# Score scratch traffic in the attention phase: each tile's write and read-back split into two interleaved DMAs, with the sync queue's waits regrouped

A Trainium2 kernel in raw Bass, reviewed for correctness before it was run.

## The reference

~~~python
import numpy as np
import jax
import jax.numpy as jnp
def _softmax(x, axis=-1):
    return jax.nn.softmax(x, axis=axis)
def _gelu(x):
    return jax.nn.gelu(x, approximate=True)
def _silu(x):
    return jax.nn.silu(x)
def _sigmoid(x):
    return jax.nn.sigmoid(x)
def _layernorm(x, axis=-1, eps=1e-05):
    m = jnp.mean(x, axis=axis, keepdims=True)
    v = jnp.var(x, axis=axis, keepdims=True)
    return (x - m) / jnp.sqrt(v + eps)
def _scatter_add(tgt, idx, src, axis=0):
    return tgt.at[idx].add(src)
def _segment_sum(src, seg, n):
    return jax.ops.segment_sum(src, seg, n)
kernel_name = 'mk_macaron_d1_jaxref_r4_95fe4b'
def setup_inputs(seed: int=0):
    np.random.seed(seed)
    _w = jnp.asarray
    def _L0_attn_setup():
        import jax, jax.numpy as jnp
        import numpy as np
        import math
        D = 256
        H = 16
        DH = D // H
        def sinusoidal_pe(length, d):
            pos = jnp.arange(length, dtype=jnp.float32)[:, None]
            div = jnp.exp(jnp.arange(0, d, 2, dtype=jnp.float32) * (-math.log(10000.0) / d))
            ang = pos * div
            return jnp.stack([jnp.sin(ang), jnp.cos(ang)], axis=-1).reshape(length, d)
        def _relative_shift(pos_score):
            B, Hh, S1, S2 = pos_score.shape
            padded = jnp.concatenate([jnp.zeros((B, Hh, S1, 1), pos_score.dtype), pos_score], axis=-1)
            padded = padded.reshape(B, Hh, S2 + 1, S1)
            return padded[:, :, 1:].reshape(B, Hh, S1, S2)
        key = jax.random.key(seed)
        ks = jax.random.split(key, 12)
        s = 0.02
        x = jax.random.normal(ks[0], (2, 512, D), dtype=jnp.float32)
        return {'x': x, 'ln_g': jnp.ones((D,), jnp.float32), 'ln_b': jnp.zeros((D,), jnp.float32), 'Wq': jax.random.normal(ks[1], (D, D), jnp.float32) * s, 'bq': jnp.zeros((D,), jnp.float32), 'Wk': jax.random.normal(ks[2], (D, D), jnp.float32) * s, 'bk': jnp.zeros((D,), jnp.float32), 'Wv': jax.random.normal(ks[3], (D, D), jnp.float32) * s, 'bv': jnp.zeros((D,), jnp.float32), 'Wp': jax.random.normal(ks[4], (D, D), jnp.float32) * s, 'Wo': jax.random.normal(ks[5], (D, D), jnp.float32) * s, 'bo': jnp.zeros((D,), jnp.float32), 'u_bias': jax.random.normal(ks[6], (H, DH), jnp.float32) * 0.05, 'v_bias': jax.random.normal(ks[7], (H, DH), jnp.float32) * 0.05}
    _L0_attn_in = _L0_attn_setup()
    def _L0_ffn_setup():
        import jax, jax.numpy as jnp
        import numpy as np
        D_MODEL = 256
        key = jax.random.key(seed)
        k_x, k_w, k_a1, k_a2 = jax.random.split(key, 4)
        x = jax.random.normal(k_x, (4, 512, D_MODEL), dtype=jnp.float32)
        weight = jax.random.normal(k_w, (D_MODEL, D_MODEL), dtype=jnp.float32) * 0.02
        aux_weight1 = jax.random.normal(k_a1, (D_MODEL, D_MODEL), dtype=jnp.float32) * 0.02
        aux_weight2 = jax.random.normal(k_a2, (D_MODEL, D_MODEL), dtype=jnp.float32) * 0.02
        bias = jnp.zeros((D_MODEL,), dtype=jnp.float32)
        return {'x': x, 'weight': weight, 'aux_weight1': aux_weight1, 'aux_weight2': aux_weight2, 'bias': bias}
    _L0_ffn_in = _L0_ffn_setup()
    _d = {'L0_attn_x': _L0_attn_in['x'], 'L0_attn_ln_g': _L0_attn_in['ln_g'], 'L0_attn_ln_b': _L0_attn_in['ln_b'], 'L0_attn_Wq': _L0_attn_in['Wq'], 'L0_attn_bq': _L0_attn_in['bq'], 'L0_attn_Wk': _L0_attn_in['Wk'], 'L0_attn_bk': _L0_attn_in['bk'], 'L0_attn_Wv': _L0_attn_in['Wv'], 'L0_attn_bv': _L0_attn_in['bv'], 'L0_attn_Wp': _L0_attn_in['Wp'], 'L0_attn_Wo': _L0_attn_in['Wo'], 'L0_attn_bo': _L0_attn_in['bo'], 'L0_attn_u_bias': _L0_attn_in['u_bias'], 'L0_attn_v_bias': _L0_attn_in['v_bias'], 'L0_ffn_weight': _L0_ffn_in['weight'], 'L0_ffn_aux_weight1': _L0_ffn_in['aux_weight1'], 'L0_ffn_aux_weight2': _L0_ffn_in['aux_weight2'], 'L0_ffn_bias': _L0_ffn_in['bias']}
    _x0 = _d['L0_attn_x']
    _d['L0_attn_x'] = jax.random.normal(jax.random.fold_in(jax.random.key(seed), 1), (8, 1024, 256), dtype=_x0.dtype)
    del _x0
    return _d
def reference(L0_attn_x, L0_attn_ln_g, L0_attn_ln_b, L0_attn_Wq, L0_attn_bq, L0_attn_Wk, L0_attn_bk, L0_attn_Wv, L0_attn_bv, L0_attn_Wp, L0_attn_Wo, L0_attn_bo, L0_attn_u_bias, L0_attn_v_bias, L0_ffn_weight, L0_ffn_aux_weight1, L0_ffn_aux_weight2, L0_ffn_bias):
    def _L0_attn_ref(x, ln_g, ln_b, Wq, bq, Wk, bk, Wv, bv, Wp, Wo, bo, u_bias, v_bias):
        import jax, jax.numpy as jnp
        import numpy as np
        import math
        D = 256
        H = 16
        DH = D // H
        def sinusoidal_pe(length, d):
            pos = jnp.arange(length, dtype=jnp.float32)[:, None]
            div = jnp.exp(jnp.arange(0, d, 2, dtype=jnp.float32) * (-math.log(10000.0) / d))
            ang = pos * div
            return jnp.stack([jnp.sin(ang), jnp.cos(ang)], axis=-1).reshape(length, d)
        def _relative_shift(pos_score):
            B, Hh, S1, S2 = pos_score.shape
            padded = jnp.concatenate([jnp.zeros((B, Hh, S1, 1), pos_score.dtype), pos_score], axis=-1)
            padded = padded.reshape(B, Hh, S2 + 1, S1)
            return padded[:, :, 1:].reshape(B, Hh, S1, S2)
        B, S, Dm = x.shape
        dh = Dm // H
        scale = dh ** (-0.5)
        pe = sinusoidal_pe(S, Dm)
        mu = jnp.mean(x, axis=-1, keepdims=True)
        var = jnp.var(x, axis=-1, keepdims=True)
        xn = (x - mu) / jnp.sqrt(var + 1e-05) * ln_g + ln_b
        q = (xn @ Wq + bq).reshape(B, S, H, dh)
        k = (xn @ Wk + bk).reshape(B, S, H, dh)
        v = (xn @ Wv + bv).reshape(B, S, H, dh)
        p = (pe @ Wp).reshape(S, H, dh)
        content = jnp.einsum('bihd,bjhd->bhij', q + u_bias, k)
        pos = jnp.einsum('bihd,jhd->bhij', q + v_bias, p)
        pos = _relative_shift(pos)
        attn = jax.nn.softmax((content + pos) * scale, axis=-1)
        head = jnp.einsum('bhij,bjhd->bihd', attn, v).reshape(B, S, Dm)
        return head @ Wo + bo
    def _L0_ffn_ref(x, weight, aux_weight1, aux_weight2, bias):
        import jax, jax.numpy as jnp
        import numpy as np
        D_MODEL = 256
        h = jnp.einsum('btc,cd->btd', x, weight)
        h = jnp.einsum('btc,cd->btd', h, aux_weight1)
        h = jnp.einsum('btc,cd->btd', h, aux_weight2)
        return jnp.tanh(h + bias)
    x = L0_attn_x
    x = x + 0.5 * _L0_ffn_ref(_layernorm(x, axis=-1), L0_ffn_weight, L0_ffn_aux_weight1, L0_ffn_aux_weight2, L0_ffn_bias)
    x = x + _L0_attn_ref(_layernorm(x, axis=-1), L0_attn_ln_g, L0_attn_ln_b, L0_attn_Wq, L0_attn_bq, L0_attn_Wk, L0_attn_bk, L0_attn_Wv, L0_attn_bv, L0_attn_Wp, L0_attn_Wo, L0_attn_bo, L0_attn_u_bias, L0_attn_v_bias)
    x = x + 0.5 * _L0_ffn_ref(_layernorm(x, axis=-1), L0_ffn_weight, L0_ffn_aux_weight1, L0_ffn_aux_weight2, L0_ffn_bias)
    return x
_drawn_inputs = setup_inputs
def setup_inputs(seed=0):
    import zlib
    import numpy as np
    out = dict(_drawn_inputs(seed))
    spreads = {'L0_attn_ln_g': (1.0, 0.6),
     'L0_attn_ln_b': (0.0, 0.723),
     'L0_attn_bq': (0.0, 0.8),
     'L0_attn_bk': (0.0, 2.0),
     'L0_attn_bv': (0.0, 0.303),
     'L0_attn_bo': (0.0, 0.1),
     'L0_ffn_bias': (0.0, 0.1)}
    factors = {'L0_attn_Wq': 8.0,
     'L0_attn_Wk': 8.0,
     'L0_attn_Wv': 4.387,
     'L0_attn_Wp': 8.0,
     'L0_attn_u_bias': 8.0,
     'L0_attn_v_bias': 8.0}
    for name, (base, spread) in spreads.items():
        noise = np.random.default_rng([zlib.crc32(name.encode()), seed]).standard_normal(out[name].shape)
        drawn = base * np.exp(spread * noise) if base else spread * noise
        out[name] = jnp.asarray(drawn.astype(out[name].dtype))
    for name, factor in factors.items():
        out[name] = (out[name] * factor).astype(out[name].dtype)
    return out
~~~

## The kernel before

This version passed the check below.

Parts that the change does not touch are left out, as marked.

~~~python
from contextlib import ExitStack
import concourse.bass as bass
from concourse import mybir
F32 = mybir.dt.float32
ALU = mybir.AluOpType
ACT = mybir.ActivationFunctionType
P = 128
B, S, D, H = 8, 1024, 256, 16
DH = D // H
C = D // P
EPS = 1e-5
SCALE = DH ** -0.5
STRIP = 32
GAPS = 4
HALF = S // 2
TILES = S // P
UNITS = H * B
NT = UNITS * TILES
BODY = 2 * TILES
LEAD = 8
READ_LAG = 4
RING = 8
PITCH = S + 1
QUAD = 4
VW = 32
GROUP = 4
ROWS = GROUP * P
GROUPS = B * S // ROWS
HEAD_RING, X1_RING, X2_RING = 3, 4, 5
X_RING = 5
BIAS_LOADS, VECTOR_LOADS = 4, 14
QK_STORES = 5 * C
def at_once(eng, sem, value):
    eng.wait_ge(sem, value)
    eng.nop(nofuse=True)
def broadcast_groups(row, n=GROUP):
    return row.unsqueeze(1).to_broadcast([P, n, D])
def row_stats(eng, src, stats):
    for t in range(GROUP):
        ins = eng.bn_stats(stats[:, t, :], src[:, t, :])
    return ins
def row_moments(eng, stats, moments):
    for t in range(GROUP):
        ins = eng.bn_aggr(moments[:, t, :], stats[:, t, :])
    return ins
def normal_rows(eng, src, moments, scale, out):
    for t in range(GROUP):
        ins = eng.tensor_scalar(out[:, t, :], src[:, t, :], moments[:, t, 0:1], scale[:, t:t + 1],
                                ALU.subtract, ALU.mult)
    return ins
def turn_rows(eng, bank0, src, ident):
    for c in range(C):
        for t in range(GROUP):
            ins = eng.transpose(bank0[:, c, t * P:(t + 1) * P], src(t, c), ident[:, :])
    return ins
def rows_times(eng, banks, xT, w):
    for t in range(GROUP):
        for c in range(C):
            ins = eng.matmul(banks[:, t // 2, (t % 2) * D:(t % 2 + 1) * D],
                             xT[:, c, t * P:(t + 1) * P], w[:, c, :], start=(c == 0), stop=(c == C - 1))
    return ins
def front_phase(nc, keep, a):
    with ExitStack() as ctx:
        def sb(name, shape, dt=F32):
            return ctx.enter_context(nc.sbuf_tensor("fr_" + name, shape, dt))
        def ring(n, name, shape, dt=F32):
            return [sb(f"{name}{k}", shape, dt) for k in range(n)]
        def sem(name):
            return ctx.enter_context(nc.semaphore("fr_" + name))
        def sems(n, name):
            return [sem(f"{name}{k}") for k in range(n)]
        w_ffn, aux1, aux2 = (sb(n, [P, C, D]) for n in ("w_ffn", "aux1", "aux2"))
        wq_rows, wk_rows, wp_rows, w_pos = (sb(n, [P, C, D]) for n in ("wq_rows", "wk_rows", "wp_rows", "w_pos"))
        pe_T = sb("pe_T", [P, C, S])
        turned_w = sb("turned_w", [P, 2, C, D])
        aux12 = sb("aux12", [P, C, D])
        ln_b_rep = sb("ln_b_rep", [P, C, P])
        cols = sb("cols", [P, 6, C])
        bv_row = sb("bv_row", [P, D])
        bq_k = sb("bq_k", [P, 2, C])
        pos = sb("pos", [P, C, S])
        zeros = sb("zeros", [P, 2 * TILES])
        ffn_in, bias_in, vectors_in, pos_w_in, score_zero, pos_out, pos_keys_in = (
            sem(n) for n in ("ffn_in", "bias_in", "vectors_in", "pos_w_in", "score_zero", "pos_out", "pos_keys_in"))
        (qk_dealt, pos_dealt, pos_blank, w_turned, w_copied, aux_mm, aux_copied, w3_mm, w3_copied, zeroed, halved, ln_b_spread, bias_mm, bq_k_ready,
         qkv_scaled, pos_mm, pos_copied) = (
            sem(n) for n in ("qk_dealt", "pos_dealt", "pos_blank", "w_turned", "w_copied", "aux_mm", "aux_copied", "w3_mm", "w3_copied", "zeroed", "halved",
                             "ln_b_spread", "bias_mm", "bq_k_ready", "qkv_scaled", "pos_mm", "pos_copied"))
        LN_G, LN_B, BQ, BK, U, V = range(6)
        x = ring(X_RING, "x", [P, GROUP, D])
        x1, x1_bo, z1, z2, act_in = (ring(2, n, [P, GROUP, D]) for n in ("x1", "x1_bo", "z1", "z2", "act_in"))
        z1T, z2T = ring(2, "z1T", [P, C, ROWS]), ring(2, "z2T", [P, C, ROWS])
# ... lines 93 to 97 left out
        ps_a, ps_b = (ctx.enter_context(nc.psum_tensor(f"fr_ps_{n}", [P, 2, 512], F32)) for n in ("a", "b"))
        ps_qk = ctx.enter_context(nc.psum_tensor("fr_ps_qk", [P, 4, 512], F32))
# ... lines 100 to 104 left out
        (turned1, zT1, ffn, biased, tanhed, x1_ready, x1_bo_ready, turned2, zT2, qk_mm, q_copied, k_copied,
         v_mm, v_copied) = (
            sem(n) for n in ("turned1", "zT1", "ffn", "biased", "tanhed", "x1_ready", "x1_bo_ready", "turned2",
                             "zT2", "qk_mm", "q_copied", "k_copied", "v_mm", "v_copied"))
        rows = a["L0_attn_x"].rearrange("b (g t p) d -> p (b g) t d", p=P, t=GROUP)
        x1_rows = a["x1"].rearrange("(g t p) d -> p g t d", p=P, t=GROUP)
        value_rows = a["values"].rearrange("(b h) p n -> b p h n", b=B)
# ... lines 112 to 122 left out
        def _(sp):
            def load(g):
                sp.dma_start(x[g % X_RING][:, :, :], rows[:, g, :, :]).then_inc(x_in[g % X_RING], 16)
            load(0)
            for dst, src in ((w_ffn, "L0_ffn_weight"), (aux1, "L0_ffn_aux_weight1"), (aux2, "L0_ffn_aux_weight2")):
                sp.dma_start(dst[:, :, :], chunks(a[src])).then_inc(ffn_in, 16)
            load(1)
            sp.dma_start(wp_rows[:, :, :], chunks(a["L0_attn_Wp"])).then_inc(pos_w_in, 16)
# ... lines 131 to 135 left out
            with nc.allow_non_contiguous_dma(reason="the zero column"):
                sp.dma_start(a["scores"].rearrange("n (t p c) -> p (n t) c", p=P, c=PITCH)[:, :, 0], zeros[:, :])\
                    .then_inc(score_zero, 16)
            for g in steps:
                if g == 0:
                    sp.wait_ge(pos_copied, 1)
                    for c in range(C):
                        sp.dma_start(a["pos_rows"][:, c * DH // C:(c + 1) * DH // C, :], pos[:, c, :])\
                            .then_inc(pos_out, 16)
                if g == 3:
                    sp.wait_ge(pos_out, 16 * C)
                    sp.wait_ge(pos_blank, 1)
                    for n in range(2):
# ... lines 149 to 157 left out
                if real(g - 1):
# ... lines 159 to 164 left out
                    sp.wait_ge(q_copied, g)
                    for o, slot in ((0, b * H + 1), (1, b * H)):
                        for c in range(C):
                            for strip in (2 * o, 2 * o + 1):
                                sp.dma_start(a["queries"][slot:slot + H, strip, c * half:(c + 1) * half,
                                                          k * ROWS:(k + 1) * ROWS], qk[k][:, o, c, :])\
                                    .then_inc(qk_out[k], 16)
# ... lines 172 to 282 left out
        def _(act):
            act.dma_start(keep["ident"][:, :], a["ident"]).then_inc(ffn_in, 16)
            with nc.allow_non_contiguous_dma(reason="vectors of 256 by feature"):
                act.dma_start(cols[:, LN_B, :], by_feature(a["L0_attn_ln_b"])).then_inc(bias_in, 16)
                for w, src in ((keep["wv"], "L0_attn_Wv"), (wq_rows, "L0_attn_Wq"), (wk_rows, "L0_attn_Wk")):
                    act.dma_start(w[:, :, :], chunks(a[src])).then_inc(bias_in, 16)
                act.dma_start(cols[:, LN_G, :], by_feature(a["L0_attn_ln_g"])).then_inc(vectors_in, 16)
                act.dma_start(bv_row[:, :], a["L0_attn_bv"].partition_broadcast(P)).then_inc(vectors_in, 16)
# ... lines 291 to 296 left out
            act.dma_start(keep["wo"][:, :, :], chunks(a["L0_attn_Wo"])).then_inc(vectors_in, 16)
            for dst, src in ((keep["b_ffn"], "L0_ffn_bias"), (keep["bo"], "L0_attn_bo")):
                act.dma_start(dst[:, :], a[src].partition_broadcast(P)).then_inc(vectors_in, 16)
            act.dma_start(keep["fold"][:, :], a["fold"]).then_inc(vectors_in, 16)
            act.wait_ge(w_turned, 1)
# ... lines 302 to 305 left out
            for g in steps:
# ... lines 307 to 320 left out
                if real(g - 1):
# ... lines 322 to 325 left out
                    for o in range(2):
                        for f in range(C):
                            ins = act.activation(
                                qk[k][:, o, f, :].rearrange("p (t u g) -> p t g u", u=P // GAPS, g=GAPS),
                                ps_qk[:, f, :].rearrange("p (t g u) -> p t g u", u=P // GAPS, g=GAPS),
                                ACT.Identity, bias=keep["b_qk"][:, o, f:f + 1])
                    ins.then_inc(q_copied, 1)
# ... lines 333 to 345 left out
        def _(dve):
            def copy_keys(g):
# ... lines 348 to 351 left out
                for f in range(C):
                    ins = dve.tensor_scalar(qk[k][:, 2, f, :], ps_qk[:, 2 + f, :], keep["b_qk"][:, 2, f:f + 1], None,
                                            ALU.add)
                ins.then_inc(k_copied, 1)
            def statistics1(g):
                dve.wait_ge(x_in[g % X_RING], 16 * (g // X_RING + 1))
                row_stats(dve, x[g % X_RING], stats1[g % 2]).then_inc(stats1_ready, 1)
                at_once(dve, stats1_ready, g + 1)
                row_moments(dve, stats1[g % 2], moments1[g % 2]).then_inc(moments1_ready, 1)
                dve.wait_ge(moments1_ready, g + 1)
                dve.tensor_scalar(variance1[g % 2][:, :], moments1[g % 2][:, :, 1], EPS, None, ALU.add)\
                    .then_inc(variance1_ready, 1)
            def normalise1(g):
# ... lines 365 to 368 left out
            def add_bias(g):
                dve.wait_ge(ffn, g + 1)
                dve.tensor_tensor(act_in[g % 2][:, :, :], ps_b[:, :, :].rearrange("p a (t d) -> p (a t) d", d=D),
                                  broadcast_groups(keep["b_ffn"][:, :]), ALU.add).then_inc(biased, 1)
            def residual(g):
                dve.wait_ge(tanhed, g + 1)
                dve.scalar_tensor_tensor(x1[g % 2][:, :, :].rearrange("p t d -> p (t d)"),
                                         act_in[g % 2][:, :, :].rearrange("p t d -> p (t d)"), 0.5,
                                         x[g % X_RING][:, :, :].rearrange("p t d -> p (t d)"), ALU.mult, ALU.add)\
                    .then_inc(x1_ready, 1)
            def copy_values(g):
                b, k = g // 2, g % 2
                dve.wait_ge(v_mm, g + 1)
                if b > 1:
                    dve.wait_ge(v_out[b % 2], 16 * (b // 2))
                dst = values[b % 2][:, :].rearrange("p (h t d) -> p t h d", h=H, d=DH)
                dve.tensor_tensor(dst[:, k * GROUP:(k + 1) * GROUP, :, :],
                                  ps_a[:, :, :].rearrange("p a (t h d) -> p (a t) h d", h=H, d=DH),
                                  broadcast_groups(keep["bv"][:, :]).rearrange("p t (h d) -> p t h d", d=DH),
                                  ALU.add).then_inc(v_copied, 1)
            def statistics2(g):
                dve.wait_ge(x1_ready, g + 1)
                row_stats(dve, x1[g % 2], stats2[g % 2]).then_inc(stats2_ready, 1)
                at_once(dve, stats2_ready, g + 1)
                row_moments(dve, stats2[g % 2], moments2[g % 2]).then_inc(moments2_ready, 1)
                dve.wait_ge(moments2_ready, g + 1)
                dve.tensor_scalar(variance2[g % 2][:, :], moments2[g % 2][:, :, 1], 1.0 + EPS, EPS * EPS, ALU.mult,
                                  ALU.add).then_inc(variance2_ready, 1)
            def add_bo(g):
                if g > 1:
                    dve.wait_ge(x1_out[g % 2], 16 * (g // 2))
                dve.tensor_tensor(x1_bo[g % 2][:, :, :], x1[g % 2][:, :, :], broadcast_groups(keep["bo"][:, :]),
                                  ALU.add).then_inc(x1_bo_ready, 1)
            def normalise2(g):
                dve.wait_ge(scale2_ready, g + 1)
# ... lines 404 to 406 left out
            def spread_ln_b():
# ... lines 408 to 410 left out
                ins.then_inc(ln_b_spread, 1)
                for w, src in (("wq", wq_rows), ("wk", wk_rows)):
                    for kk in range(C):
                        ins = dve.tensor_copy(keep[w][:, kk, :].rearrange("p (c h d) -> p c h d", c=C, h=H),
                                              dealt(src[:, kk, :]))
                ins.then_inc(qk_dealt, 1)
            def biases():
                dve.wait_ge(bias_mm, 1)
                dve.wait_ge(vectors_in, 16 * VECTOR_LOADS)
                dve.tensor_tensor(keep["bv"][:, :], ps_b[:, 0, 0:D], bv_row[:, :], ALU.add)
                dve.tensor_tensor(bq_k[:, :, :].rearrange("p i c -> p (i c)"), ps_b[:, 1, 0:4],
                                  cols[:, BQ:BK + 1, :].rearrange("p i c -> p (i c)"), ALU.add).then_inc(bq_k_ready, 1)
                dve.wait_ge(bq_k_ready, 1)
                dve.tensor_tensor(keep["b_qk"][:, 0, :], bq_k[:, 0, :], cols[:, U, :], ALU.add)
                dve.tensor_tensor(keep["b_qk"][:, 1, :], bq_k[:, 0, :], cols[:, V, :], ALU.add)
                dve.tensor_copy(keep["b_qk"][:, 2, :], bq_k[:, 1, :])
                for w in ("wq", "wk", "wv"):
# ... lines 428 to 436 left out
                if g == -2:
                    biases()
                if real(g - 1):
                    copy_keys(g - 1)
                if real(g + 4):
                    statistics1(g + 4)
                if real(g + 2):
                    add_bias(g + 2)
                if real(g + 4):
                    normalise1(g + 4)
                if real(g + 2):
                    residual(g + 2)
                if real(g - 1):
                    copy_values(g - 1)
                if real(g + 2):
                    statistics2(g + 2)
                    add_bo(g + 2)
                    normalise2(g + 2)
        @block.gpsimd
        def _(pool):
            pool.memset(keep["pos_keys"][P // 2:P, :], 0.0).then_inc(pos_blank, 1)
            pool.wait_ge(halved, 1)
            pool.wait_ge(pos_blank, 1)
            for g in steps:
                if real(g + 4):
                    pool.wait_ge(variance1_ready, g + 5)
                    pool.tensor_tensor(scale1[g % 2][:, :], variance1[g % 2][:, :], keep["minus_half"][:, :], ALU.pow)\
                        .then_inc(scale1_ready, 1)
                if real(g + 2):
                    pool.wait_ge(variance2_ready, g + 3)
                    pool.tensor_tensor(scale2[g % 2][:, :], variance2[g % 2][:, :], keep["minus_half"][:, :], ALU.pow)\
                        .then_inc(scale2_ready, 1)
def attention_phase(nc, keep, a):
    with ExitStack() as ctx:
        def sb(name, shape, dt=F32):
            return ctx.enter_context(nc.sbuf_tensor("at_" + name, shape, dt))
        def psum(name, shape):
            return ctx.enter_context(nc.psum_tensor("at_" + name, shape, F32))
        def sem(name):
            return ctx.enter_context(nc.semaphore("at_" + name))
        def sems(name, n):
            return [sem(f"{name}{k}") for k in range(n)]
        pos_out = sb("pos_out", [P, RING, S])
        pos_in = sb("pos_in", [P, RING, S])
        neg_max = sb("neg_max", [P, RING])
        prob = [sb(f"prob{k}", [P, TILES, QUAD * P]) for k in range(2)]
        left = [sb(f"left{k}", [P, S]) for k in range(2)]
        right = [sb(f"right{k}", [P, HALF]) for k in range(2)]
        v_in = [sb(f"v_in{k}", [P, P]) for k in range(2)]
        v_aug = [sb(f"v_aug{k}", [P, TILES, VW]) for k in range(2)]
        head_T = sb("head_T", [P, P])
        inverse = sb("inverse", [P, QUAD])
        head = [sb(f"head{k}", [P, TILES * DH]) for k in range(2)]
        ps_pos, ps_con, ps_turn = (psum(n, [P, 2, 512]) for n in ("ps_pos", "ps_con", "ps_turn"))
        ps_pv, ps_head = psum("ps_pv", [P, P]), psum("ps_head", [P, QUAD, VW])
        written, read = sems("written", RING), sems("read", RING)
        q_in, k_in, vals_in, head_out = (sems(n, 2) for n in ("q_in", "k_in", "vals_in", "head_out"))
        first_in, p_ready = sem("first_in"), sem("p_ready")
        (pos_mm, pos_copied, con_mm, scored, shifted, turned, exped, pv_mm, pv_copied, head_mm, inverted,
         normed, v_ready, cleared, blanked) = (
            sem(n) for n in ("pos_mm", "pos_copied", "con_mm", "scored", "shifted", "turned", "exped",
                             "pv_mm", "pv_copied", "head_mm", "inverted", "normed", "v_ready", "cleared", "blanked"))
        class Tile:
            def __init__(self, r, t):
                self.r, self.t = r, t
                self.unit_in_body, self.i = t // TILES, t % TILES
                self.slot, self.side = t % RING, self.unit_in_body % 2
            def count(self, each=1, add=0):
                return self.r * (BODY * each) + (self.t * each + add)
            def rounds(self, n, add=0):
                return self.r * (16 * BODY // n) + 16 * (self.t // n + add)
            def units(self, each=1, add=0):
                return self.r * (2 * each) + (self.unit_in_body * each + add)
            def quads(self, add=0):
                return self.r * (BODY // QUAD) + (self.t // QUAD + add)
            def real(self):
                return not isinstance(self.r, int) or 0 <= self.r * BODY + self.t < NT
            def last_unit(self):
                return isinstance(self.r, int) and self.r * 2 + self.unit_in_body == UNITS - 1
            def past(self, n):
                return not isinstance(self.r, int) or self.r * BODY + self.t - n >= 0
            def unit(self):
                return self.r * 2 + self.unit_in_body
        def rounds(eng, step):
            last = NT // BODY - 1
            for t in range(BODY):
                step(0, t)
            with eng.Fori(1, last) as r:
                for t in range(BODY):
                    step(r, t)
            for t in range(BODY + 12):
                step(last, t)
        score_dram = a["scores"]
        block = ctx.enter_context(nc.Block())
        @block.sync
        def _(sp):
            def load_queries(u):
                if u.past(BODY):
                    at_once(sp, con_mm, u.units(TILES, -TILES))
                at_once(sp, pos_mm, u.units(TILES))
                rows = 2 * STRIP if u.last_unit() else P
                sp.dma_start(left[u.side][0:rows:2, :],
                             a["queries"][u.unit() + 1].rearrange("s d m -> (s d) m")[0:rows // 2, :])\
                    .then_inc(q_in[u.side], 16)
            def load_keys(u):
                if u.past(BODY):
                    at_once(sp, con_mm, u.units(TILES, -TILES))
                sp.dma_start(right[u.side][0:2 * STRIP:2, :], a["keys"][u.unit()].rearrange("n d m -> (n d) m"))\
                    .then_inc(k_in[u.side], 16)
            def load_values(u):
                if u.past(BODY):
                    at_once(sp, v_ready, u.units(1, -1))
                sp.dma_start(v_in[u.side][:, :], a["values"][u.unit(), :, :]).then_inc(vals_in[u.side], 16)
            def write(w):
                at_once(sp, pos_copied, w.count(1, 1))
                dst = score_dram[w.side, w.i * P * PITCH:(w.i + 1) * P * PITCH]
                sp.dma_start(dst.rearrange("(g u c) -> u g c", g=GAPS, c=PITCH)[:, :, 1:], pos_out[:, w.slot, :])\
                    .then_inc(written[w.slot], 16)
            def read_back(t):
                if t.i == 0:
                    at_once(sp, written[t.slot], t.rounds(RING, 1))
                if t.i + 1 < TILES:
                    n = Tile(t.r, t.t + 1)
                    at_once(sp, written[n.slot], n.rounds(RING, 1))
                if t.past(RING):
                    at_once(sp, turned, t.count(2, 2 - 2 * RING))
                src = score_dram[t.side, (t.i * P + 1) * S:(t.i * P + 1 + P) * S]
                sp.dma_start(pos_in[:, t.slot, :], src.rearrange("(g u c) -> u g c", g=GAPS, c=S))\
                    .then_inc(read[t.slot], 16)
            def store_head(t):
                at_once(sp, normed, t.units(2, 2))
                sp.dma_start(a["heads"][t.unit(), :, :].rearrange("(g u) n -> u g n", g=GAPS), head[t.side][:, :])\
                    .then_inc(head_out[t.side], 16)
            def step(r, t):
                w = Tile(r, t + LEAD)
                if w.real():
                    write(w)
                back = Tile(r, t + LEAD - READ_LAG)
                if back.real():
                    read_back(back)
                for at, load in ((0, load_queries), (1, load_keys), (2, load_values)):
                    if t % TILES == at and Tile(r, t - at + TILES).real():
                        load(Tile(r, t - at + TILES))
                done = Tile(r, t - TILES)
                if t % TILES == 7 and done.real():
                    store_head(done)
            sp.wait_ge(blanked, 1)
            sp.dma_start(left[1][2 * STRIP:P:2, :], a["queries"][0].rearrange("s d m -> (s d) m")[STRIP:2 * STRIP, :])\
                .then_inc(first_in, 16)
            load_queries(Tile(0, 0))
            load_keys(Tile(0, 0))
            load_values(Tile(0, 0))
            for w in range(LEAD):
                write(Tile(0, w))
                if w >= READ_LAG:
                    read_back(Tile(0, w - READ_LAG))
            rounds(sp, step)
            for k in range(2):
                sp.wait_ge(head_out[k], 16 * UNITS // 2)
        @block.tensor
        def _(pe):
            def strips(t, side, first, banks, signal):
                for n in range(2):
                    rows = slice(first + STRIP * n, first + STRIP * (n + 1))
                    ins = pe.matmul(banks[:, n, :], left[side][rows, t.i * P:(t.i + 1) * P],
                                    right[side][rows, :], start=True, stop=True)
                ins.then_inc(signal, 1)
            def content_room(t):
                if t.i == 0:
                    pe.wait_ge(q_in[t.side], t.r * 16 + 16)
                    pe.wait_ge(k_in[t.side], t.r * 16 + 16)
                if t.past(1):
                    pe.wait_ge(scored, t.count())
            def positional_room(t):
                if t.i == 0:
                    pe.wait_ge(p_ready, t.units(1, 1))
                if t.past(1):
                    pe.wait_ge(pos_copied, t.count())
            def turn(t):
                pe.wait_ge(shifted, t.count(1, 1))
                for n in range(2):
                    if t.past(1):
                        pe.wait_ge(exped, t.count(2, n - 1))
                    for j in range(4):
                        kt = 4 * n + j
                        ins = pe.transpose(ps_turn[:, n, j * P:(j + 1) * P],
                                           pos_in[:, t.slot, kt * P:(kt + 1) * P], keep["ident"][:, :])
                    ins.then_inc(turned, 1)
            def times_values(t, part):
                if part == 0:
                    pe.wait_ge(v_ready, t.units(1, 1))
                    pe.wait_ge(exped, t.count(2, 2 * QUAD))
                    if t.past(QUAD):
                        pe.wait_ge(pv_copied, t.quads())
                for kt in range(TILES // QUAD * part, TILES // QUAD * (part + 1)):
                    for g in range(QUAD):
                        ins = pe.matmul(ps_pv[VW * g:VW * (g + 1), :], v_aug[t.side][:, kt, :],
                                        prob[t.t // QUAD % 2][:, kt, g * P:(g + 1) * P],
                                        start=(kt == 0), stop=(kt == TILES - 1))
                if part == QUAD - 1:
                    ins.then_inc(pv_mm, 1)
            def turn_heads(t):
                pe.wait_ge(pv_copied, t.quads(1))
                if t.past(QUAD):
                    pe.wait_ge(normed, t.quads())
                pe.transpose(ps_head[:, :, :].rearrange("p g v -> p (g v)"), head_T[:, :], keep["ident"][:, :])\
                    .then_inc(head_mm, 1)
            def step(r, t):
                if Tile(r, t).real():
                    content_room(Tile(r, t))
                if Tile(r, t + LEAD).real():
                    positional_room(Tile(r, t + LEAD))
                if Tile(r, t).real():
                    strips(Tile(r, t), Tile(r, t).side, 0, ps_con, con_mm)
                if Tile(r, t + LEAD).real():
                    strips(Tile(r, t + LEAD), Tile(r, t).side, 2 * STRIP, ps_pos, pos_mm)
                part = (t - 6) % QUAD
                if Tile(r, t - 6 - part).real():
                    times_values(Tile(r, t - 6 - part), part)
                if part == 0 and Tile(r, t - 10).real():
                    turn_heads(Tile(r, t - 10))
                if Tile(r, t - 2).real():
                    turn(Tile(r, t - 2))
            pe.wait_ge(cleared, 1)
            pe.wait_ge(first_in, 16)
            for t in range(LEAD):
                positional_room(Tile(0, t))
                strips(Tile(0, t), 1, 2 * STRIP, ps_pos, pos_mm)
            rounds(pe, step)
        @block.scalar
        def _(act):
            def copy_positional(t):
                act.wait_ge(pos_mm, t.count(1, 1))
                if t.past(RING):
                    act.wait_ge(written[t.slot], t.rounds(RING))
                act.activation(pos_out[:, t.slot, :], ps_pos[:, :, :].rearrange("p a m -> p (a m)"), ACT.Copy)\
                    .then_inc(pos_copied, 1)
            def exponentials(t):
                if t.i % QUAD == 0 and t.past(2 * QUAD):
                    act.wait_ge(pv_mm, t.quads(-1))
                for n in range(2):
                    act.wait_ge(turned, t.count(2, n + 1))
                    k = t.t % QUAD
                    act.activation(prob[t.t // QUAD % 2][:, 4 * n:4 * n + 4, k * P:(k + 1) * P],
                                   ps_turn[:, n, :].rearrange("p (j i) -> p j i", i=P), ACT.Exp)\
                        .then_inc(exped, 1)
            def step(r, t):
                if Tile(r, t + LEAD).real():
                    copy_positional(Tile(r, t + LEAD))
                if Tile(r, t - 2).real():
                    exponentials(Tile(r, t - 2))
            for t in range(LEAD):
                copy_positional(Tile(0, t))
            rounds(act, step)
        @block.vector
        def _(dve):
            def total(t):
                dve.wait_ge(con_mm, t.count(1, 1))
                dve.wait_ge(read[t.slot], t.rounds(RING, 1))
                if t.past(RING):
                    dve.wait_ge(shifted, t.count(1, 1 - RING))
                dve.nop(nofuse=True)
                dve.tensor_tensor_reduce(pos_in[:, t.slot, :], ps_con[:, :, :].rearrange("p a m -> p (a m)"),
                                         pos_in[:, t.slot, :], -SCALE, 3.0e38, ALU.add, ALU.min,
                                         neg_max[:, t.slot:t.slot + 1]).then_inc(scored, 1)
            def copy_products(t):
                dve.wait_ge(pv_mm, t.quads(1))
                if t.past(QUAD):
                    dve.wait_ge(head_mm, t.quads())
                dve.tensor_copy(head_T[:, :], ps_pv[:, :]).then_inc(pv_copied, 1)
            def normalise(t):
                dve.wait_ge(head_mm, t.quads(1))
                if t.past(QUAD):
                    dve.wait_ge(normed, t.quads())
                dve.reciprocal(inverse[:, :], ps_head[:, :, DH]).then_inc(inverted, 1)
                dve.wait_ge(inverted, t.quads(1))
                if t.i == 0 and t.past(BODY):
                    dve.wait_ge(head_out[t.side], t.r * 16 + 16 * (t.unit_in_body // 2))
                q = t.i // QUAD
# ... lines 716 to 727 left out
        def _(pool):
            def less_maximum(t):
                at_once(pool, scored, t.count(1, 1))
                pool.tensor_scalar(pos_in[:, t.slot, :], pos_in[:, t.slot, :], -1.0, neg_max[:, t.slot:t.slot + 1],
                                   ALU.mult, ALU.add).then_inc(shifted, 1)
            def copy_values(t):
                pool.wait_ge(vals_in[t.side], t.r * 16 + 16 * (t.unit_in_body // 2 + 1))
                if t.past(BODY):
                    pool.wait_ge(pv_mm, t.units(2, -2))
                pool.nop(nofuse=True)
                pool.tensor_copy(v_aug[t.side][:, :, 0:DH], v_in[t.side][:, :].rearrange("p (j d) -> p j d", d=DH))\
                    .then_inc(v_ready, 1)
            def copy_pos_keys(u):
                if u.past(BODY):
                    pool.wait_ge(pos_mm, u.units(TILES, -TILES))
                    pool.wait_ge(shifted, u.count(1, 3 - 2 * TILES))
                    pool.nop(nofuse=True)
                pool.tensor_copy(right[1 - u.side][P // 2:P, :],
                                 keep["pos_keys"][P // 2:P, bass.ds(u.unit() % H * HALF, HALF)]).then_inc(p_ready, 1)
                at_once(pool, p_ready, u.units(1, 1))
            def step(r, t):
                if Tile(r, t).real():
# ... lines 750 to 766 left out
def closing_phase(nc, keep, a):
    with ExitStack() as ctx:
        def ring(n, name, shape, dt=F32):
            return [ctx.enter_context(nc.sbuf_tensor(f"cl_{name}{k}", shape, dt)) for k in range(n)]
        def sem(name):
            return ctx.enter_context(nc.semaphore("cl_" + name))
# ... lines 773 to 780 left out
        ps_head, ps_proj, ps_z, ps_ffn = (ctx.enter_context(nc.psum_tensor("cl_ps_" + n, [P, 2, 512], F32))
# ... lines 782 to 868 left out
        def _(dve):
            def add_bias(g):
# ... lines 871 to 873 left out
                dve.tensor_tensor(act_in[g % 2][:, :, :], ps_ffn[:, :, :].rearrange("p a (t d) -> p (a t) d", d=D),
                                  broadcast_groups(keep["b_ffn"][:, :]), ALU.add).then_inc(biased, 1)
            def normalise(g):
                dve.wait_ge(scale_ready, g + 1)
# ... lines 878 to 880 left out
            def residual_out(g):
# ... lines 882 to 884 left out
                dve.scalar_tensor_tensor(out[g % 2][:, :, :].rearrange("p t d -> p (t d)"),
                                         act_in[g % 2][:, :, :].rearrange("p t d -> p (t d)"), 0.5,
                                         x2[g % X2_RING][:, :, :].rearrange("p t d -> p (t d)"), ALU.mult, ALU.add)\
                    .then_inc(out_ready, 1)
            def residual(g):
# ... lines 890 to 893 left out
                dve.tensor_tensor(x2[g % X2_RING][:, :, :], ps_proj[:, :, :].rearrange("p a (t d) -> p (a t) d", d=D),
                                  x1_bo[g % X1_RING][:, :, :], ALU.add).then_inc(x2_ready, 1)
            def statistics(g):
                dve.wait_ge(x2_ready, g + 1)
                row_stats(dve, x2[g % X2_RING], stats[g % 2]).then_inc(stats_ready, 1)
                at_once(dve, stats_ready, g + 1)
                row_moments(dve, stats[g % 2], moments[g % 2]).then_inc(moments_ready, 1)
                dve.wait_ge(moments_ready, g + 1)
                dve.tensor_scalar(variance[g % 2][:, :], moments[g % 2][:, :, 1], EPS, None, ALU.add)\
                    .then_inc(variance_ready, 1)
            for g in steps:
# ... lines 905 to 919 left out
def macaron_layer(nc, a):
    def scratch(name, shape, dt=F32):
        a[name] = nc.dram_tensor("scratch_" + name, shape, dt, kind="Internal").ap()
    scratch("scores", [2, S * PITCH])
    scratch("pos_rows", [H, DH, S])
    scratch("queries", [UNITS + 1, 4, DH, S])
# ... lines 926 to 929 left out
    with ExitStack() as ctx:
        def sb(name, shape, dt=F32):
            return ctx.enter_context(nc.sbuf_tensor("keep_" + name, shape, dt))
# ... lines 933 to 942 left out
_INS = ['L0_attn_x', 'L0_attn_ln_g', 'L0_attn_ln_b', 'L0_attn_Wq', 'L0_attn_bq', 'L0_attn_Wk', 'L0_attn_bk',
        'L0_attn_Wv', 'L0_attn_bv', 'L0_attn_Wp', 'L0_attn_Wo', 'L0_attn_bo', 'L0_attn_u_bias', 'L0_attn_v_bias',
        'L0_ffn_weight', 'L0_ffn_aux_weight1', 'L0_ffn_aux_weight2', 'L0_ffn_bias']
def constants():
# ... lines 947 to 952 left out
    return {"pe_T": np.ascontiguousarray(pe.T, dtype=np.float32), "ident": np.eye(P, dtype=np.float32),
            "fold": np.tile(np.eye(VW, dtype=np.float32), (P // VW, 1))}
def kernel(**inputs):
# ... lines 956 to 962 left out
    for name, x in given.items():
        arrays[f"in_{name}_dram"] = x
        args[name] = nc.dram_tensor(f"in_{name}_dram", x.shape, _mybir.dt.from_np(x.dtype), kind="ExternalInput").ap()
    args["out"] = nc.dram_tensor("out_0_dram", [B, S, D], F32, kind="ExternalOutput").ap()
# ... lines 967 to 970 left out
~~~

## The change

The relative shift sends each tile's positional scores through a DRAM scratch, with one write DMA and one read-back DMA per tile. This version cuts each transfer into `PARTS = 2` halves by partition parity and issues them alternately, so that write and read traffic interleave on the DMA engines. The waits are gathered in `may_write` and `may_read` ahead of the halves. The semaphore targets in `rounds` are scaled to match, and the read-back relies on the pipeline order behind `pos_copied` for a free `pos_in` slot.

~~~diff
--- before.py
+++ after.py
@@ -18,8 +18,9 @@
 NT = UNITS * TILES
 BODY = 2 * TILES
 LEAD = 8
 READ_LAG = 4
+PARTS = 2
 RING = 8
 PITCH = S + 1
 QUAD = 4
 VW = 32
@@ -503,9 +504,9 @@
                 self.slot, self.side = t % RING, self.unit_in_body % 2
             def count(self, each=1, add=0):
                 return self.r * (BODY * each) + (self.t * each + add)
             def rounds(self, n, add=0):
-                return self.r * (16 * BODY // n) + 16 * (self.t // n + add)
+                return self.r * (16 * PARTS * BODY // n) + 16 * PARTS * (self.t // n + add)
             def units(self, each=1, add=0):
                 return self.r * (2 * each) + (self.unit_in_body * each + add)
             def quads(self, add=0):
                 return self.r * (BODY // QUAD) + (self.t // QUAD + add)
@@ -546,35 +547,44 @@
             def load_values(u):
                 if u.past(BODY):
                     at_once(sp, v_ready, u.units(1, -1))
                 sp.dma_start(v_in[u.side][:, :], a["values"][u.unit(), :, :]).then_inc(vals_in[u.side], 16)
-            def write(w):
+            def part(rows, n):
+                return rows[:, n:GAPS:PARTS]
+            def may_write(w):
                 at_once(sp, pos_copied, w.count(1, 1))
+            def write(w, n):
                 dst = score_dram[w.side, w.i * P * PITCH:(w.i + 1) * P * PITCH]
-                sp.dma_start(dst.rearrange("(g u c) -> u g c", g=GAPS, c=PITCH)[:, :, 1:], pos_out[:, w.slot, :])\
+                sp.dma_start(part(dst.rearrange("(g u c) -> u g c", g=GAPS, c=PITCH)[:, :, 1:], n),
+                             pos_out[n:P:PARTS, w.slot, :])\
                     .then_inc(written[w.slot], 16)
-            def read_back(t):
+            def may_read(t):
                 if t.i == 0:
                     at_once(sp, written[t.slot], t.rounds(RING, 1))
                 if t.i + 1 < TILES:
                     n = Tile(t.r, t.t + 1)
                     at_once(sp, written[n.slot], n.rounds(RING, 1))
-                if t.past(RING):
-                    at_once(sp, turned, t.count(2, 2 - 2 * RING))
+            def read_back(t, n):
                 src = score_dram[t.side, (t.i * P + 1) * S:(t.i * P + 1 + P) * S]
-                sp.dma_start(pos_in[:, t.slot, :], src.rearrange("(g u c) -> u g c", g=GAPS, c=S))\
+                sp.dma_start(pos_in[n:P:PARTS, t.slot, :],
+                             part(src.rearrange("(g u c) -> u g c", g=GAPS, c=S), n))\
                     .then_inc(read[t.slot], 16)
+            def write_and_read(w, back):
+                if w.real():
+                    may_write(w)
+                if back.real():
+                    may_read(back)
+                for n in range(PARTS):
+                    if w.real():
+                        write(w, n)
+                    if back.real():
+                        read_back(back, n)
             def store_head(t):
                 at_once(sp, normed, t.units(2, 2))
                 sp.dma_start(a["heads"][t.unit(), :, :].rearrange("(g u) n -> u g n", g=GAPS), head[t.side][:, :])\
                     .then_inc(head_out[t.side], 16)
             def step(r, t):
-                w = Tile(r, t + LEAD)
-                if w.real():
-                    write(w)
-                back = Tile(r, t + LEAD - READ_LAG)
-                if back.real():
-                    read_back(back)
+                write_and_read(Tile(r, t + LEAD), Tile(r, t + LEAD - READ_LAG))
                 for at, load in ((0, load_queries), (1, load_keys), (2, load_values)):
                     if t % TILES == at and Tile(r, t - at + TILES).real():
                         load(Tile(r, t - at + TILES))
                 done = Tile(r, t - TILES)
@@ -586,11 +596,9 @@
             load_queries(Tile(0, 0))
             load_keys(Tile(0, 0))
             load_values(Tile(0, 0))
             for w in range(LEAD):
-                write(Tile(0, w))
-                if w >= READ_LAG:
-                    read_back(Tile(0, w - READ_LAG))
+                write_and_read(Tile(0, w), Tile(0, w - READ_LAG))
             rounds(sp, step)
             for k in range(2):
                 sp.wait_ge(head_out[k], 16 * UNITS // 2)
         @block.tensor
~~~

## The check

The check is the build for the chip, then a run in the instruction-level simulator with its race detector on. The run must end, and the outputs must be finite and agree with the reference within bounds. The ways it can end:

A. it passes
B. a data race: two accesses to the same memory (SBUF, PSUM or DRAM) that nothing orders, a PSUM bank conflict among them
C. a semaphore race: a wait that different increments can meet, or an increment or clear that is not ordered with a wait and can change what the wait sees
D. deadlock or hang: instructions wait on each other for ever, whether the build finds the cycle, the simulator stops, or the run times out
E. NaN or inf turns up in an output or on the way
F. wrong values: finite, but they differ from the reference by more than the check allows
G. a read of memory that was never written or still holds another tile's data, or an access out of bounds
H. the build refuses the kernel: no space, an operand or instruction that the hardware rules do not allow, or a check of the builder such as low-precision accumulation
I. the chip stops the program with an error

## The review, before the run

**Slot reuse of `pos_in` (greatest risk).** `read_back(t, n)` overwrites `pos_in[:, t.slot, :]`. That slot was last used by tile t-8: `total` on Vector, `less_maximum` on GpSimd, then `turn` on TensorE. The old code ordered this with `at_once(sp, turned, t.count(2, 2 - 2 * RING))`. The new `may_read` waits only on `written`, so some other wait must cover the reuse.

Steady state: SP step t runs `may_write` for tile t+8 and reads back tile t+4, which needs tile t-4 turned.
- `pos_copied` for tile t+8 comes from ScalarE step t, after step t-1 ran `exponentials(t-3)`.
- That call waited for `turned` of tile t-3, and `turned` follows `shifted` and `scored`.
- The removed wait is therefore implied, with one tile to spare, whenever `w.real()` holds.

Drain: `rounds` runs `for t in range(BODY + 12): step(last, t)` with last = 63.
- `Tile(63, t + 8)` is real only for t < 8. `Tile(63, t + 4)` is real for t < 12. For t = 8..11, `may_write` is skipped and the read-backs of tiles 12..15 are still issued.
- The last `pos_copied` wait is for tile 15, at t = 7. ScalarE copies tile 15 before `exponentials(5)`, so this proves only that tile 4 is turned.
- Tile 12 reuses tile 4's slot: covered.
- Tile 13 reuses slot 5, and tile 5 must be turned. On TensorE, `turn` of tile 5 is the last item of step 7, after the `strips` that signal `pos_mm` for tile 15. `content_room(7)` proves tile 6 scored, hence `total(5)` done, but neither `less_maximum(5)` nor `turn(5)`.
- Tile 14 has the same gap against tile 6. Tile 15 has it against tile 7, where even `total(7)` is unordered.

Other SP waits in the drain do not help:
- `written[n.slot]` for tiles 13, 14 and 15 concerns DMAs that leave after `pos_copied`. Tile 15 has i = 7 and waits on nothing in `may_read`.
- The loads at t = 8..10 would be for tile 16, which is not real.
- `store_head` at t = 7 waits for `normed` of the previous round's last unit. Its product transpose is issued in TensorE step 6, before `turn(5)`.
- The next `store_head` comes only at t = 15.

So the DMA write of tile 13 into slot 5 has no order against GpSimd's in-place update and TensorE's transposes of tile 5. If it lands early, values are wrong too. For tile 15, `read[7]` may also rise before `total(7)` has waited on it.

**Semaphore counts.** Each tile now gives 2 × 16 = 32 on `written[slot]` and on `read[slot]`. `rounds(8, 1)` is 64r + 32(t//8 + 1), and a slot serves two tiles per round, so 64 matches. Every wait is for a full multiple of 32, so both halves must have landed, provided that no later tile's increments on the same semaphore can arrive before the wait, as tile 15's on `read[7]` may. Safe.

**Half shapes.** Partition p = 4u + g. `rows[:, n:GAPS:PARTS]` takes g = n, n+2, giving [32, 2, 1024]. `n:P:PARTS` takes partitions n, n+2, n+4, …, giving 64 in the same order. The halves are disjoint and cover the tile.

**Scratch `scores`.** Read i covers writes i and i+1. `may_read` awaits the next write, and the previous read-back (or the i == 0 branch) awaited its own. A write over tile w-16 = t-8 follows `scored` of tile t-1, so the older reads are finished. The interleaved write is four tiles ahead. Safe.

**`pos_out`.** `copy_positional` still waits on `written` with the scaled target. Safe.

**Deadlock.** `may_read` now precedes the issue of tile t+8's write, but awaits tile t+5, which was issued three steps earlier. No cycle.

**Prologue.** Read-backs 0..7 use fresh slots, and negative tiles fail `real()`. Safe.

**Numerics and uninitialised reads.** No arithmetic changes, and both halves are written before they are read.

The place that deserves the least trust is the read-back in SP steps 9 to 11 of the last round.

A 6%, B 83%, C 4%, D 1%, E 1%, F 3%, G 1%, H 1%, I 0%.

Forecast: B

## The result

The version failed with a data race.

~~~text
RaceCondition: Single-core race (core 0)
WRITE(at_pos_in) without proper synchronization with prior op READ(at_pos_in) which is PE instruction #21191, but this WRITE is only synchronized with PE instructions through #21182. The current op is SDMA packets on HWDGE queue of SP (qSPDynamicHW) engines 0,1,2,3,4,5,6,7,8,9,10,11,12,13,14,15 (#4811 on engine 0).
Prior Instruction I-4049 :  PE Matmult wait:S[at_exped]>=2025 out=[dt.float32@at_ps_turn_set:[[1024, 128], [1, 128]]] in=[dt.float32@keep_ident_set:[[128, 128], [1, 128]], dt.float32@at_pos_in_set+5120:[[8192, 128], [1, 128]]] start_tensor_calc=True stop_tensor_calc=True is_transpose=True tile_size=(128, 128) tile_position=(0, 0) 
Current Instruction I-2884 :  SP DMACopy out=[dt.float32@at_pos_in_set+5120:[[16384, 64], [1, 1], [1, 1024]]] in=[dt.float32@scratch_scores_set+1705984:[[1024, 32], [65536, 2], [1, 1024]]] queue=qSPDynamicHW mode=Copy oob_is_err=True cce_op=AluOpType.bypass single_packet=False ant_dge_precooked=False  update:S[at_read5]+=16
~~~

## The repair

A later version passed the same check. Against the failing version:

~~~diff
--- before.py
+++ after.py
@@ -565,18 +565,20 @@
                     at_once(sp, written[n.slot], n.rounds(RING, 1))
             def read_back(t, n):
                 src = score_dram[t.side, (t.i * P + 1) * S:(t.i * P + 1 + P) * S]
                 sp.dma_start(pos_in[n:P:PARTS, t.slot, :],
                              part(src.rearrange("(g u c) -> u g c", g=GAPS, c=S), n))\
                     .then_inc(read[t.slot], 16)
             def write_and_read(w, back):
                 if w.real():
                     may_write(w)
+                elif back.real():
+                    at_once(sp, turned, back.count(2, 2 - 2 * RING))
                 if back.real():
                     may_read(back)
                 for n in range(PARTS):
                     if w.real():
                         write(w, n)
                     if back.real():
                         read_back(back, n)
             def store_head(t):
                 at_once(sp, normed, t.units(2, 2))
~~~

## Why

**The fault.** The change rewrote the waits before the read-back DMA. The old `read_back` held `if t.past(RING):` with `at_once(sp, turned, t.count(2, 2 - 2 * RING))`. That wait kept the DMA out of `pos_in[:, t.slot, :]` until TensorE had transposed the tile eight earlier in the same slot. The new `may_read` waits only on `written`, which says that the scores are in DRAM and does not wait for the `pos_in` slot to be free.

In the loop another wait covers the gap. SP step t calls `may_write` for tile t+8, which waits on `pos_copied`. ScalarE makes that copy in step t, after `exponentials(t-3)` in step t-1. That call waited for `turned` of tile t-3, and the read-back needs only tile t-4.

The cover ends when writes run out. In `for t in range(BODY + 12)` of the last round, `w = Tile(63, t + 8)` is real only for t < 8, while the read-back of tile t+4 goes on to t = 11. In steps 8 to 11 `may_write` is skipped. The newest `pos_copied` known to SP is tile 15's, from step 7, and it proves only that tile 4 is turned. Tile 12 may therefore reuse slot 4, but tile 13 has no order against tile 5 in slot 5.

**The message, number by number.**
- The DMA updates `S[at_read5]` and writes at offset 5120 = 5 × 1024, partition step 2 with 64 partitions. It is half n = 0 into slot 5.
- Its source offset is 1705984. Subtracting side 1, 1024 × 1025 = 1049600, leaves 656384 = 641 × 1024. 641 = 5 × 128 + 1, so i = 5 on side 1, which is tile 13.
- The prior read waits for `S[at_exped]>=2025`. In `turn` with n = 0 that is 2T − 1, so T = 1013 = 63 × 16 + 5. This is the first transpose of tile 5 in the last round.
- The DMA is ordered after PE only through #21182, and the read is #21191, nine later. In TensorE step 7 the last `pos_mm` matmul of tile 15 is followed by `times_values` with part 1, which issues 2 × 4 = 8 matmuls, and then by that transpose. Eight plus one is nine, so #21182 fits the matmul that `pos_copied` stands for.

**The repair.** It adds `elif back.real():` with `at_once(sp, turned, back.count(2, 2 - 2 * RING))`. This is the deleted wait, restored only where `may_write` does not run. For tile 13 (number 1021) the target is 2042 − 14 = 2028 = 2 × 1014, so tile 1013 has signalled both of its `turned` increments. `turned` follows `shifted`, which follows `scored`, so Vector's and GpSimd's uses of the slot are finished too. The order is a real semaphore wait, so it cures the fault and does not merely quiet the detector.

Inside the loop `real()` is always true, so the branch adds nothing there. The repaired version passed without a `turned` wait in the loop, so the implied order there satisfied the check.

The rest of the change is kept by the passing version and has nothing to do with the fault: `PARTS`, the scaled `rounds`, the half-tile access patterns and the alternating issue.

**Not settled.** The tool reported only this pair. By the same count, tiles 14 and 15 had the same gap against tiles 6 and 7, and GpSimd's in-place update of tile 5 was also unordered. None of these was reported in a run. Whether any output value would have changed is not run.

## On a chip

Nothing in the code holds the DMA of tile 13 back until TensorE has read tile 5 from slot 5, so on a chip an early landing would feed new scores into tile 5's softmax and could give wrong values, and nothing in the code would report it. The Trainium skill's architecture overview says that engines synchronise only through semaphores and that unsynchronised access to the same memory is a real hazard. How often the timing would go wrong is not shown by any run.

## The review in hindsight

The review named both the case and the pair of accesses that the tool reported. It did not stop at the loop, where "The removed wait is therefore implied, with one tile to spare, whenever `w.real()` holds". The deciding step was to test that condition in the drain: "For t = 8..11, `may_write` is skipped and the read-backs of tiles 12..15 are still issued." It then worked out that tile 12 is safe and tile 13 is the first unsafe one, which is the tile in the report.

One step was thinner than the rest. `store_head` was ruled out by where TensorE issues its transpose, but `normed` is signalled by Vector, and Vector's own program order before `normalise` could also carry ordering. The step order of Vector is among the lines left out, so the printed code alone does not close this. The report, which puts the DMA's knowledge of PE at #21182, does.

## What to carry to other kernels

When a wait is removed because another wait implies it, write down the condition under which the other wait is executed, and follow both through the prologue and the drain. In a software pipeline whose stages run at different leads, the leading stage ends first, and any order borrowed from it ends with it. A wait that data has arrived at the source does not show that the destination slot is free. Here restoring the slot wait only for the trips without a leading stage was enough to pass.
